# A change to a kernel

A Trainium2 kernel in raw Bass. Each change is traced through the code before it is run; then its result is given, and at the end why.

## The inputs

From the reference program:

~~~python
kernel_name = 'mk_prb_d1_jaxref_r4_4b6281'
~~~

The reference program's inputs, by name, type and shape:

~~~text
L0_attn_hidden_states: float32 [1, 2048, 512]
L0_attn_in_proj_w: float32 [2048, 512]
L0_attn_conv_w: float32 [1024, 4]
L0_attn_conv_b: float32 [1024]
L0_attn_x_proj_w: float32 [64, 1024]
L0_attn_dt_proj_w: float32 [1024, 32]
L0_attn_dt_proj_b: float32 [1024]
L0_attn_A: float32 [1024, 16]
L0_attn_D: float32 [1024]
L0_attn_out_proj_w: float32 [512, 1024]
L0_ffn_gate_w: float32 [64, 512]
L0_ffn_w_gate: float32 [64, 512, 352]
L0_ffn_w_up: float32 [64, 512, 352]
L0_ffn_w_down: float32 [64, 352, 512]
L0_ffn_sw_gate: float32 [512, 704]
L0_ffn_sw_up: float32 [512, 704]
L0_ffn_sw_down: float32 [704, 512]
~~~

## The kernel

This version passes the check below. Parts that the changes do not touch are left out, as marked.

~~~python
from contextlib import ExitStack
import concourse.bass as bass
from concourse import mybir
F32 = mybir.dt.float32
I32 = mybir.dt.int32
U32 = mybir.dt.uint32
ALU = mybir.AluOpType
ACT = mybir.ActivationFunctionType
AX = mybir.AxisListType.X
P = 128
T, H = 2048, 512
KH = H // P
CH = 512
NCH = T // CH
TJ = CH // P
DI, NS, RANK, TAPS = 1024, 16, 32, 4
ND = DI // P
STEPS = NCH * ND
E, TOPK, CAP, I = 64, 6, 64, 352
NP = E // 2
ISH = 704
NI = (ISH + P - 1) // P
ITAIL = ISH - (NI - 1) * P
IK = [(0, 128), (128, 128), (256, 96)]
XS = H + E
ROWS = T + CAP
# ... lines 27 to 33 stand in the diff
        def sb(name, shape, dt=F32):
            return ctx.enter_context(nc.sbuf_tensor(name, shape, dt))
        def ps(name, shape):
            return ctx.enter_context(nc.psum_tensor(name, shape, F32))
        def sem(name):
# ... lines 39 to 45 stand in the diff
        cb = sb("conv_b", [P, ND])
        stats = sb("ln_stats", [P, TJ, 6])
        mv = sb("ln_mean_var", [P, TJ, 2])
        vare = sb("ln_var_eps", [P, TJ])
        mhalf = sb("minus_half", [P, TJ])
        rstd = sb("ln_rstd", [P, TJ])
        xs = sb("xn_scores", [P, TJ, XS])
# ... lines 53 to 63 left out
        tioi = sb("token_rank_i", [P, NCH * TJ], I32)
        tio = sb("token_rank", [P, NCH * TJ])
# ... lines 66 to 70 left out
        V = sb("rank_T", [E, T])
        lst = sb("slot_rank", [E, CAP])
        lt1 = sb("slot_tmp1", [E, CAP])
        lt2 = sb("slot_tmp2", [E, CAP])
        lidx = sb("slot_token", [E, CAP])
        lid2 = sb("slot_token_pairs", [NP, 2 * CAP])
        xr = sb("conv_in", [P, ND, CH + TAPS - 1])
# ... lines 78 to 83 stand in the diff
        pS = ps("p_small", [P, CH])
        lg = pS[:, 0:TJ * E].rearrange("p (j e) -> p j e", j=TJ)
        pV = pS[0:E, :]
        pL_gather = pIn[0][:, 0:NP]
        pL_scatter = pIn[1][0:CAP, 0:E]
        s_x, s_w = sem("x_loaded"), sem("weights_loaded")
        s_const, s_ident = sem("constants_set"), sem("identity_set")
        s_var, s_rstd, s_xn = sem("var_ready"), sem("rstd_ready"), sem("xn_ready")
        s_xT, s_xnT = sem("xT_in_psum"), sem("xnT_ready")
        s_lps, s_lT, s_lg = sem("logitsT_in_psum"), sem("logitsT_ready"), sem("logits_in_psum")
        s_sh, s_ex, s_sc = sem("shift_ready"), sem("exp_ready"), sem("scores_ready")
        s_val, s_vps, s_V = sem("rank_ready"), sem("rankT_in_psum"), sem("rankT_ready")
# ... lines 96 to 133 stand in the diff
        @block.gpsimd
        def _(pool):
            pool.memset(zero[:, :], 0.0).then_inc(s_z, 1)
            pool.memset(ident[:, :], 0.0).then_inc(s_ident, 1)
# ... lines 138 to 142 left out
            pool.iota(tioi[:, :], [[-P, NCH * TJ]], base=T, channel_multiplier=-1).then_inc(s_const, 1)
            pool.iota(sioi[:, :], [[1, CAP]], base=0, channel_multiplier=0).then_inc(s_const, 1)
            pool.sem_inc(s_xns, 16)
            pool.sem_inc(s_xts, 16)
            pool.wait_ge(s_const, 1)
            with pool.Fori(0, NCH) as c:
# ... lines 149 to 151 left out
        def _(dve):
            dve.memset(xr[:, :, CH:CH + TAPS - 1], 0.0).then_inc(s_conv, ND)
# ... lines 154 to 157 left out
            PRE, PER = 3, TJ + TJ + 1 + 1 + 1 + TJ + TJ + 1 + TOPK + 1 + ND * (TAPS - 2)
            with dve.Fori(0, NCH) as c:
                done = [0]
                def chain(ins):
                    done[0] += 1
                    return ins.then_inc(s_dve, 1)
                def settled(apart=False):
                    dve.wait_ge(s_dve, PER * c + (PRE + done[0]))
                    if apart:
                        dve.sem_inc(s_past, 1)
                settled()
                dve.wait_ge(s_x, 32)
                for j in range(TJ):
                    chain(dve.bn_stats(stats[:, j, :], x[:, bass.ds(c * TJ + j, 1), :].rearrange("p a h -> p (a h)")))
# ... lines 172 to 181 left out
                def conv(d):
                    for k in range(TAPS - 1):
# ... lines 184 to 187 left out
                        ins = dve.scalar_tensor_tensor(acc[:, d % 2, :], xr[:, d, k:k + CH], cw[:, d, k:k + 1],
# ... lines 189 to 204 left out
                dve.sem_inc(s_past, 1)
# ... lines 206 to 208 left out
                for j in range(TJ):
                    chain(dve.max_index(ix[:, j, :], m8[:, j, :], xs[:, j, H:XS]))
# ... lines 211 to 220 left out
                dve.tensor_tensor(val[:, :, :], chosen[:, :, :],
                                  tio[:, bass.ds(c * TJ, TJ)].unsqueeze(2).to_broadcast([P, TJ, E]), ALU.mult).then_inc(s_val, 1)
# ... lines 223 to 225 left out
            base, n = PRE + PER * NCH, 0
            dve.wait_ge(s_V, NCH)
# ... lines 228 to 237 left out
            dve.scalar_tensor_tensor(lt2[:, :], lst[:, :], 0.0, lt1[:, :], ALU.is_gt, ALU.mult).then_inc(s_dve, 1)
            dve.wait_ge(s_dve, base + n + 2)
            dve.scalar_tensor_tensor(lidx[:, :], sio[:, :], float(T), lt2[:, :], ALU.add, ALU.subtract).then_inc(s_dve, 1)
# ... lines 241 to 245 left out
            dve.tensor_copy(gidx[:, NP:], pL_gather[:, 0:1]).then_inc(s_idx, 1)
            dve.tensor_copy(sidx[:, 1:], pL_scatter).then_inc(s_idx, 1)
            dve.tensor_copy(sidx[:, 0:1], pL_scatter[:, 0:1]).then_inc(s_idx, 1)
# ... lines 249 to 255 stand in the diff
                act.wait_ge(s_xT, c + 1)
                act.activation(xnT[:, :, bass.ds(c * CH, CH)], pT[:, :, :], ACT.Copy).then_inc(s_xnT, 1)
                act.wait_ge(s_lps, c + 1)
                act.activation(lT[:, :], pL[:, :], ACT.Copy).then_inc(s_lT, 1)
                act.wait_ge(s_halo, c + 1)
# ... lines 261 to 272 stand in the diff
                act.activation(ex[:, :, :], sh[:, :, :], ACT.Exp).then_inc(s_ex, 1)
                for d in range(2, ND):
# ... lines 275 to 308 stand in the diff
                pe.sem_inc(s_past, 1)
# ... lines 310 to 317 stand in the diff
                    ins = pe.transpose(pV[:, j * P:(j + 1) * P], val[:, j, :], ident[:, :])
                ins.then_inc(s_vps, 1)
                for d in range(ND):
                    pe.wait_ge(s_xt, ND * c + (d + 1))
# ... lines 322 to 327 stand in the diff
            pe.transpose(pL_gather, lid2[:, :], ident[0:NP, 0:NP])
            pe.transpose(pL_scatter, lidx[:, :], ident[0:E, 0:E]).then_inc(s_lps2, 1)
def stage2(nc, io, keep):
    with ExitStack() as ctx:
        def sb(name, shape, dt=F32):
            return ctx.enter_context(nc.sbuf_tensor(name, shape, dt))
        def ps(name, shape):
            return ctx.enter_context(nc.psum_tensor(name, shape, F32))
        def sem(name):
            return ctx.enter_context(nc.semaphore(name))
        xnT, ident, gidx, sidx = keep["xnT"], keep["ident"], keep["gidx"], keep["sidx"]
        Bb = sb("B_bcast", [P, NS, CH])
        Cb = sb("C_bcast", [P, NS, CH])
# ... lines 341 to 350 stand in the diff
        zr, zl = sb("dt_relu", [P, CH]), sb("dt_ln", [P, CH])
        dt = sb("dt", [P, 2, CH])
# ... lines 353 to 359 stand in the diff
        xg = sb("tokens_of_pair", [P, 2, XS])
        xgT = sb("tokens_T", [P, KH, P])
        sg = sb("silu_g", [P, I])
        hh = sb("expert_h", [P, I])
        hT = sb("expert_h_T", [P, len(IK), P])
        yo = sb("expert_y", [P, 2, H])
        wsc = sb("score_of_slot", [P, STEPS + 2])
        gi = sb("gather_rows", [P, 2], I32)
        si = sb("scatter_rows", [CAP, 2, 2], I32)
        hps = ps("p_state", [P, 2, GS, CH])
        pY = ps("p_y", [P, CH])
        pG, pU = ps("p_g", [P, CH]), ps("p_u", [P, CH])
        pM = ps("p_misc", [P, CH])
        s_par = sem("params_loaded")
        s_tile = [sem(f"tile_loaded{u}") for u in range(2)]
        s_B = [sem(f"B_loaded{q}") for q in range(4)]
        s_C = [sem(f"C_loaded{q}") for q in range(4)]
        s_wg, s_wu, s_wd = sem("w_gate_loaded"), sem("w_up_loaded"), sem("w_down_loaded")
        s_xg = [sem(f"tokens_gathered{u}") for u in range(2)]
        s_yz = sem("zero_rows_set")
        s_gi, s_si = sem("gather_rows_set"), sem("scatter_rows_set")
        s_sa, s_sb = sem("scattered_a"), sem("scattered_b")
        s_dtps, s_zr, s_za, s_ze, s_zl, s_dt, s_dtx = (sem("dt_in_psum"), sem("dt_relu_ready"), sem("dt_abs_ready"), sem("dt_exp_ready"),
# ... lines 383 to 390 stand in the diff
        s_yd, s_g, s_gst, s_c0 = sem("y_skip_ready"), sem("gated_ready"), sem("gated_stored"), sem("carry_cleared")
        wg_v = io["w_gate"].rearrange("n a (p k) i -> n p a k i", k=KH)
        wu_v = io["w_up"].rearrange("n a (p k) i -> n p a k i", k=KH)
        block = ctx.enter_context(nc.Block())
        @block.sync
        def _(sp):
            sp.dma_start(A[:, :, :], io["A"]).then_inc(s_par, 16)
            sp.dma_start(Dp[:, :], io["D"]).then_inc(s_par, 16)
            sp.dma_start(dtb[:, :], io["dt_b"]).then_inc(s_par, 16)
            def load_tile(c, d):
                u = d % 2
# ... lines 402 to 408 stand in the diff
            load_tile(0, 0)
            sp.sem_inc(s_gst, 32)
            with sp.Fori(0, NCH) as c:
                for d in range(ND):
                    i = ND * c + d
                    if d == 0:
                        for q in range(4):
                            sp.wait_ge(s_dbx, NG * ND * c + 2 * (q + 1))
                            load_bc(Bb, 0, c, q, s_B)
                            sp.wait_ge(s_hc, NG * ND * c + 2 * (q + 1))
                            load_bc(Cb, NS, c, q, s_C)
                    for w, w_v, s_used, s_loaded in ((wg, wg_v, s_gps, s_wg), (wu, wu_v, s_ups, s_wu)):
                        sp.wait_ge(s_used, i + 1)
                        sp.dma_start(w[:, :, :, :], w_v[i]).then_inc(s_loaded, 16)
                    sp.wait_ge(s_g, i + 1)
                    sp.dma_start(io["g_d"][i], gb[:, 1 - d % 2, :]).then_inc(s_gst, 16)
                    load_tile(c, d + 1)
            sp.wait_ge(s_g, STEPS + 1)
            sp.dma_start(io["g_d"][STEPS], gb[:, 1, :]).then_inc(s_gst, 16)
            sp.wait_ge(s_gst, 16 * (STEPS + 3))
            sp.wait_ge(s_tile[0], 64 * (STEPS // 2 + 1))
        @block.gpsimd
        def _(pool):
            pool.sem_inc(s_dbx, NG)
            pool.memset(yo[:, :, :], 0.0).then_inc(s_yz, 1)
            pool.iota(si[:, :, :], [[0, 2], [0, 2]], base=T, channel_multiplier=1).then_inc(s_si, 1)
            pool.wait_ge(s_yz, 1)
            pool.dma_start(io["moe_a"][T:ROWS, :], yo[0:CAP, 0, :]).then_inc(s_sa, 16)
            pool.dma_start(io["moe_b"][T:ROWS, :], yo[0:CAP, 0, :]).then_inc(s_sb, 16)
            def gather(n, u):
                pool.tensor_copy(gi[:, u:u + 1], gidx[:, n:n + 1] if isinstance(n, int) else gidx[:, bass.ds(n, 1)]).then_inc(s_gi, 1)
                pool.wait_ge(s_gi, n + 1)
                pool.sem_inc(s_past, 1)
                pool.indirect_dma_start(xg[:, u, :], None, io["xn_d"],
                                        bass.IndirectOffsetOnAxis(ap=gi[:, u:u + 1].bitcast(U32), axis=0)).then_inc(s_xg[u], 16)
            def scatter(n, u, last=False):
                pool.wait_ge(s_yo, n + 1)
                pool.wait_ge(s_sa, 16 * n + 16)
                pool.wait_ge(s_sb, 16 * n + 16)
                if not last:
                    for a in range(2):
                        at = n + NP * a
                        col = sidx[:, at:at + 1] if isinstance(n, int) else sidx[:, bass.ds(at, 1)]
                        pool.tensor_copy(si[:, 1 - u, a:a + 1], col).then_inc(s_si, 1)
                pool.wait_ge(s_si, 2 * n + (1 if last else 3))
                pool.sem_inc(s_past, 1)
                for a, (acc, s_s) in enumerate(((io["moe_a"], s_sa), (io["moe_b"], s_sb))):
                    pool.indirect_dma_start(acc, bass.IndirectOffsetOnAxis(ap=si[:, u, a:a + 1].bitcast(U32), axis=0),
                                            yo[CAP * a:CAP * a + CAP, u, :], None, compute_op=ALU.add).then_inc(s_s, 16)
            gather(0, 0)
            with pool.Fori(0, NCH) as c:
                with pool.Fori(0, ND // 2) as j:
                    for u in range(2):
                        i = ND * c + (2 * j + u)
                        pool.wait_ge(s_dtx, i + 1)
                        for g in range(NG):
                            if g % 2 == 0:
                                pool.wait_ge(s_B[g // 2], 16 * c + 16)
                            pool.wait_ge(s_scan, NG * i + (g + 1))
                            pool.tensor_tensor(dbx[:, g % 2, :, :], dtx[:, u, :].unsqueeze(1).to_broadcast([P, GS, CH]),
                                               Bb[:, GS * g:GS * g + GS, :], ALU.mult).then_inc(s_dbx, 1)
                            if g == GATHER_AT:
                                pool.wait_ge(s_xT, i + 1)
                                gather(i + 1, 1 - u)
                            if g == SCATTER_AT:
                                scatter(i, u)
            scatter(STEPS, 0)
            scatter(STEPS + 1, 1, last=True)
            pool.wait_ge(s_sa, 16 * (STEPS + 3))
            pool.wait_ge(s_sb, 16 * (STEPS + 3))
        @block.vector
        def _(dve):
# ... lines 481 to 487 stand in the diff
            def next_dt(n, u, half):
                dve.wait_ge(s_zl, n + 1)
                dve.tensor_tensor(dt[:, u, :], zr[:, :], zl[:, :], ALU.add).then_inc(s_dt, 1)
                dve.wait_ge(s_dt, n + 2)
                dve.wait_ge(s_tile[u], 64 * half)
                dve.tensor_tensor(dtx[:, u, :], dt[:, u, :], xt[:, u, :], ALU.mult).then_inc(s_dtx, 1)
            def skip_and_gate(n, u, d):
# ... lines 495 to 503 stand in the diff
                    for u in range(2):
                        i = ND * c + (2 * j + u)
                        half = ND // 2 * c + (j + 1)
                        for g in range(NG):
                            dve.wait_ge(s_dA, NG * i + (g + 1))
                            dve.wait_ge(s_dbx, NG * i + (NG + g + 1))
                            for s in range(GS):
                                n = GS * g + s
                                ins = dve.tensor_tensor_scan(
                                    hps[:, g % 2, s, :], hps[:, g % 2, s, :], dbx[:, g % 2, s, :],
                                    carry[:, bass.ds(i, 1), n:n + 1].rearrange("p a b -> p (a b)"), ALU.mult, ALU.add)
                            ins.then_inc(s_scan, 1)
                            dve.wait_ge(s_scan, NG * i + (g + 3))
                            dve.wait_ge(s_sum, NG * i + max(g, 1))
                            if g % 2 == 0:
# ... lines 519 to 536 stand in the diff
                act.wait_ge(s_dtps, n + 1)
                act.wait_ge(s_dt, n + 1)
                b = dtb[:, d:d + 1] if isinstance(d, int) else dtb[:, bass.ds(d, 1)]
                act.activation(zr[:, :], pM[:, :], ACT.Relu, bias=b)
                act.activation(zl[:, :], pM[:, :], ACT.Abs, bias=b).then_inc(s_za, 1)
                act.wait_ge(s_za, n + 1)
                act.activation(zl[:, :], zl[:, :], ACT.Exp, scale=-1.0).then_inc(s_ze, 1)
                act.wait_ge(s_ze, n + 1)
                act.activation(zl[:, :], zl[:, :], ACT.Ln, bias=1.0).then_inc(s_zl, 1)
            def weight_outputs(n, u):
                col = wsc[:, n:n + 1] if isinstance(n, int) else wsc[:, bass.ds(n, 1)]
                act.wait_ge(s_yps, n + 1)
                act.wait_ge(s_sa, 16 * n + 16)
                act.wait_ge(s_sb, 16 * n + 16)
                act.activation(yo[:, u, :], pG[:, :], ACT.Copy, scale=col).then_inc(s_yo, 1)
            def load_wd(n):
                for m, (at, k) in enumerate(IK):
                    act.dma_start(wd[0:k, :, m, :], io["w_down"][n][:, at:at + k, :].rearrange("a p h -> p a h")).then_inc(s_wd, 16)
            def take_hT(n):
                act.wait_ge(s_hTps, n + 1)
                act.activation(hT[:, :, :].rearrange("p m s -> p (m s)"), pU[:, 0:len(IK) * P], ACT.Copy).then_inc(s_hT, 1)
            softplus(0, 0)
            act.wait_ge(s_c0, 9)
            with act.Fori(0, NCH) as c:
                with act.Fori(0, ND // 2) as j:
                    for u in range(2):
                        i = ND * c + (2 * j + u)
                        d = 2 * j + u
                        def save_carry(row, g):
                            act.activation(carry[:, bass.ds(row, 1), GS * g:GS * g + GS].rearrange("p a b -> p (a b)"),
                                           hps[:, g % 2, :, CH - 1], ACT.Copy).then_inc(s_cry, 1)
                        act.wait_ge(s_dt, i + 2)
                        for g in range(NG):
                            act.wait_ge(s_hc, NG * i + (NG + g - 1))
                            if g < 2:
                                save_carry(i + (ND - 1), g + NG - 2)
                            else:
                                save_carry(i + ND, g - 2)
                            act.wait_ge(s_cry, NG * i + (g + 1))
                            for s in range(GS):
# ... lines 577 to 601 stand in the diff
            weight_outputs(STEPS + 1, 1)
        @block.tensor
        def _(pe):
            for s_free in (s_gps, s_ups, s_hTps, s_yps):
                pe.sem_inc(s_free, 1)
            pe.sem_inc(s_sum, 2)
            def dt_proj(n, u, half):
                pe.wait_ge(s_tile[u], 64 * half)
                pe.matmul(pM[:, :], wdt[:, u, :], ts[:, u, :], start=True, stop=True).then_inc(s_dtps, 1)
            def tokens_T(n, u, half):
                pe.wait_ge(s_xg[u], 16 * half)
                xgk = xg[:, u, 0:H].rearrange("s (p k) -> s k p", k=KH)
                for k in range(KH):
                    ins = pe.transpose(pM[:, k * P:(k + 1) * P], xgk[:, k, :], ident[:, :])
                ins.then_inc(s_xTps, 1)
            def gate_or_up(n, pX, w, s_w, s_done):
                pe.wait_ge(s_w, 16 * n + 16)
                for k in range(KH):
                    for a in range(2):
                        r = slice(CAP * a, CAP * a + CAP)
                        ins = pe.matmul(pX[r, 0:I], xgT[:, k, r], w[:, a, k, :], start=k == 0, stop=k == KH - 1)
                ins.then_inc(s_done, 1)
            def down(n):
                pe.wait_ge(s_hT, n + 1)
                pe.wait_ge(s_wd, 16 * len(IK) * (n + 1))
                for m, (at, k) in enumerate(IK):
                    for a in range(2):
                        r = slice(CAP * a, CAP * a + CAP)
                        ins = pe.matmul(pG[r, :], hT[0:k, m, r], wd[0:k, a, m, :], start=m == 0, stop=m == len(IK) - 1)
                ins.then_inc(s_yps, 1)
            dt_proj(0, 0, 1)
            pe.wait_ge(s_za, 1)
            tokens_T(0, 0, 1)
            pe.wait_ge(s_c0, 9)
            with pe.Fori(0, NCH) as c:
                with pe.Fori(0, ND // 2) as j:
                    for u in range(2):
                        i = ND * c + (2 * j + u)
                        half = ND // 2 * c + (j + 1)
                        def sum_states(g):
                            pe.wait_ge(s_hc, NG * i + (NG + g + 1))
                            if g == 0:
                                pe.wait_ge(s_yd, i + 1)
                            for s in range(GS):
                                ins = pe.matmul(pY[:, :], ident[:, :], hc[:, g % 3, s, :], start=g + s == 0, stop=g == NG - 1 and s == GS - 1)
                            ins.then_inc(s_sum, 1)
                        sum_states(0)
                        pe.wait_ge(s_xT, i + 1)
# ... lines 650 to 677 stand in the diff
    with ExitStack() as ctx:
        def sb(name, shape, dt=F32):
            return ctx.enter_context(nc.sbuf_tensor(name, shape, dt))
        def ps(name, shape):
            return ctx.enter_context(nc.psum_tensor(name, shape, F32))
        def sem(name):
            return ctx.enter_context(nc.semaphore(name))
        xnT = keep["xnT"]
        swg, swu = sb("sw_gate", [P, KH, ISH]), sb("sw_up", [P, KH, ISH])
        swd = sb("sw_down", [P, NI, H])
        wo = sb("w_out", [P, ND, H])
        gc = sb("gated_chunk", [P, ND, CH])
        xc, ma, mb = sb("x_chunk", [P, TJ, H]), sb("moe_a_chunk", [P, TJ, H]), sb("moe_b_chunk", [P, TJ, H])
        sg = sb("shared_silu", [P, 2, CH])
        hs = sb("shared_h", [P, NI, CH])
        res = sb("out_tile", [P, 2, H])
        pG = [ps(f"p_shared_g{b}", [P, CH]) for b in range(2)]
        pU = [ps(f"p_shared_u{b}", [P, CH]) for b in range(2)]
        pO = [ps(f"p_out{b}", [P, H]) for b in range(2)]
        s_w, s_gc, s_xc = sem("weights3_loaded"), sem("gated_loaded"), sem("residuals_loaded")
        s_gu, s_sg, s_hs, s_o = sem("shared_gu_in_psum"), sem("shared_silu_ready"), sem("shared_h_ready"), sem("out_in_psum")
        s_past = sem("wait_passed3")
        s_p1, s_base, s_res, s_st = sem("residual_part"), sem("residual_ready"), sem("out_ready"), [sem(f"out_stored{b}") for b in range(2)]
        tok = "(c j p) h -> c p j h"
        x_v = io["x"].rearrange(tok, p=P, j=TJ)
        ma_v, mb_v = (io[m][0:T, :].rearrange(tok, p=P, j=TJ) for m in ("moe_a", "moe_b"))
        out_v = io["out"].rearrange("(c j p) h -> c j p h", p=P, j=TJ)
        g_v = io["g_d"][1:STEPS + 1].rearrange("(c d) p t -> c p d t", d=ND)
# ... lines 706 to 708 left out
        def _(sp):
            sp.dma_start(swg[:, :, :], io["sw_gate"].rearrange("(k p) i -> p k i", p=P)).then_inc(s_w, 16)
            sp.dma_start(swu[:, :, :], io["sw_up"].rearrange("(k p) i -> p k i", p=P)).then_inc(s_w, 16)
            sp.dma_start(swd[:, 0:NI - 1, :], io["sw_down"][0:(NI - 1) * P, :].rearrange("(m p) h -> p m h", p=P)).then_inc(s_w, 16)
            sp.dma_start(swd[0:ITAIL, NI - 1, :], io["sw_down"][(NI - 1) * P:ISH, :]).then_inc(s_w, 16)
            sp.dma_start(wo[:, :, :], io["w_out"]).then_inc(s_w, 16)
            for b in range(2):
                sp.sem_inc(s_st[b], 16)
# ... lines 717 to 751 left out
        def _(act):
            with act.Fori(0, NCH) as c:
                for m, n in enumerate(rows):
                    act.wait_ge(s_gu, NI * c + (m + 1))
                    act.wait_ge(s_hs, NI * c + (m + 1))
                    act.activation(sg[0:n, m % 2, :], pG[m % 2][0:n, :], ACT.Silu).then_inc(s_sg, 1)
        @block.tensor
        def _(pe):
            pe.sem_inc(s_o, 1)
            pe.wait_ge(s_w, 80)
            with pe.Fori(0, NCH) as c:
                for m, n in enumerate(rows):
                    pe.wait_ge(s_hs, NI * c + (m + 1))
                    pe.sem_inc(s_past, 1)
                    for pX, w in ((pG, swg), (pU, swu)):
                        for k in range(KH):
                            ins = pe.matmul(pX[m % 2][0:n, :], w[:, k, m * P:m * P + n], xnT[:, k, bass.ds(c * CH, CH)],
                                            start=k == 0, stop=k == KH - 1)
                    ins.then_inc(s_gu, 1)
                pe.wait_ge(s_gc, 16 * c + 16)
                for j in range(TJ):
# ... lines 773 to 781 left out
                    for m, n in enumerate(rows):
                        ins = pe.matmul(pO[j % 2][:, :], hs[0:n, m, t], swd[0:n, m, :], start=False, stop=m == NI - 1)
                    ins.then_inc(s_o, 1)
def layer_kernel(nc, io):
    with ExitStack() as ctx:
        keep = {
            "xnT": ctx.enter_context(nc.sbuf_tensor("xn_T", [P, KH, T], F32)),
            "ident": ctx.enter_context(nc.sbuf_tensor("identity", [P, P], F32)),
            "gidx": ctx.enter_context(nc.sbuf_tensor("gather_lists", [P, NP + 1], I32)),
            "sidx": ctx.enter_context(nc.sbuf_tensor("scatter_lists", [CAP, E + 1], I32)),
        }
        with ExitStack() as first:
            keep["ssm"] = first.enter_context(nc.sbuf_tensor("x_proj_out", [E, T], F32))
# ... lines 795 to 797 left out
def kernel(**inputs):
    import numpy as np
    import concourse.bacc as bacc
    from concourse.bass_utils import run_bass_kernel_spmd
# ... lines 802 to 816 stand in the diff
        "w_dt": np.concatenate([wdt, wdt[:1]]),
        "dt_b": np.concatenate([dtb, dtb[:, :1]], axis=1),
        "A": tiled(v["A"]),
        "D": np.concatenate([col(v["D"])] * 2, axis=1),
        "w_out": tiled(v["out_proj_w"].T),
        "w_router": tiled(v["gate_w"].T),
        "w_gate": pairs(v["w_gate"]), "w_up": pairs(v["w_up"]),
        "w_down": np.concatenate([pairs(v["w_down"])[:1], pairs(v["w_down"])]),
        "sw_gate": v["sw_gate"], "sw_up": v["sw_up"], "sw_down": v["sw_down"],
    }
# ... lines 827 to 833 stand in the diff
    layer_kernel(nc, io)
    r = run_bass_kernel_spmd(nc, [{f"in_{k}": a for k, a in arrays.items()}], core_ids=[0])
    return r.results[0]["out"].reshape(1, T, H)
~~~

## The check

Each version is built for the chip and then run in the instruction-level simulator with its race detector on. The run must end, and the outputs must be finite and agree with the reference within bounds. A version can fail by a data race, a semaphore race, a deadlock, NaN or inf, wrong values, a read of memory that it has not written, or a refusal by the build. The simulator fills memory that was never written with NaN and refuses most reads of bytes that still belong to an earlier tile.

## Change 1, to the kernel above

~~~diff
--- before.py
+++ after.py
@@ -27,7 +27,9 @@
 GS = 2
 NG = NS // GS
 EPS = 1e-5
-GATHER_AT, SCATTER_AT = 1, 4
+GATHER_AT, SCATTER_AT = 1, 5
+SKIP_AT, NEXT_DT_AT, HH_AT = 1, 6, 7
+TOKENS_AT, WEIGHT_AT, SILU_AT, SOFTPLUS_AT = 1, 3, 5, 6
 assert NP == STEPS
 def stage1(nc, io, keep):
     with ExitStack() as ctx:
@@ -39,7 +41,7 @@
             return ctx.enter_context(nc.semaphore(name))
         xnT, ssm, ident, gidx, sidx = keep["xnT"], keep["ssm"], keep["ident"], keep["gidx"], keep["sidx"]
         x = sb("x_in", [P, NCH * TJ, H])
-        win = sb("w_in_x", [P, KH, DI])
+        win = sb("w_in", [P, KH, 2 * DI])
         wgate = sb("w_router", [P, KH, E])
         wxp = sb("w_x_proj", [P, ND, E])
         cw = sb("conv_w", [P, ND, TAPS])
@@ -78,6 +80,7 @@
         acc = sb("conv_acc", [P, 2, CH])
         xt = sb("conv_out", [P, ND, CH])
         zero = sb("zeros", [P, XS])
+        sz = sb("silu_gate", [P, 2, CH])
         pT = ps("p_xT", [P, KH, CH])
         pL = ps("p_logits_ssm", [E, CH])
         pIn = [ps(f"p_in{b}", [P, CH]) for b in range(2)]
@@ -96,38 +99,56 @@
         s_in, s_acc, s_conv, s_xt = sem("in_proj_in_psum"), sem("conv_first_tap"), sem("conv_done"), sem("conv_out_ready")
         s_sps, s_ssm = sem("ssm_in_psum"), sem("ssm_ready")
         s_xns, s_xts, s_bcs = sem("xn_stored"), sem("xt_stored"), sem("bc_stored")
+        s_win = sem("w_in_loaded")
+        s_zps, s_sz, s_szs = sem("gate_in_psum"), sem("silu_gate_ready"), [sem(f"silu_gate_stored{b}") for b in range(2)]
         s_z, s_zd = sem("zeros_set"), sem("zeros_stored")
         s_dve, s_halo = sem("vector_chain"), sem("halo_moved")
         s_past = sem("wait_passed")
         s_lid, s_lps2, s_idx = sem("lists_ready"), sem("lists_in_psum"), sem("lists_stored")
+        order = [("x", 0), ("x", 1)]
+        for d in range(2, ND):
+            order += [("x", d)] + ([("gate", d - 2)] if d - 2 < ND // 2 else [])
+        order += [("gate", d) for d in range(ND // 2, ND)]
+        bank = {tile: n % 2 for n, tile in enumerate(order)}
         xn_v = io["xn_d"][0:T, :].rearrange("(c j p) h -> c p j h", p=P, j=TJ)
         block = ctx.enter_context(nc.Block())
         @block.sync
         def _(sp):
             sp.dma_start(x[:, 0:TJ, :], io["x"][0:CH, :].rearrange("(j p) h -> p j h", p=P)).then_inc(s_x, 16)
-            sp.dma_start(win[:, :, :], io["w_in_x"]).then_inc(s_w, 16)
             sp.dma_start(wgate[:, :, :], io["w_router"]).then_inc(s_w, 16)
             sp.dma_start(wxp[:, :, :], io["w_x_proj"]).then_inc(s_w, 16)
             sp.dma_start(cw[:, :, :], io["conv_w"]).then_inc(s_w, 16)
             sp.dma_start(cb[:, :], io["conv_b"]).then_inc(s_w, 16)
             sp.wait_ge(s_x, 16)
+            sp.dma_start(win[:, :, :], io["w_in"]).then_inc(s_win, 16)
             sp.dma_start(x[:, TJ:, :], io["x"][CH:T, :].rearrange("(j p) h -> p j h", p=P)).then_inc(s_x, 16)
             sp.wait_ge(s_z, 1)
             sp.dma_start(io["xn_d"][T:ROWS, :], zero[0:CAP, :]).then_inc(s_zd, 16)
             sp.dma_start(io["xt_d"][STEPS], zero[:, 0:CH]).then_inc(s_zd, 16)
+            sp.dma_start(io["sz_d"][STEPS], zero[:, 0:CH]).then_inc(s_zd, 16)
             sp.dma_start(io["ts_d"][NCH], zero[0:RANK, 0:CH]).then_inc(s_zd, 16)
             with sp.Fori(0, T // P) as n:
                 sp.dma_start(io["moe_a"][bass.ds(n * P, P), :], zero[:, 0:H]).then_inc(s_zd, 16)
                 sp.dma_start(io["moe_b"][bass.ds(n * P, P), :], zero[:, 0:H]).then_inc(s_zd, 16)
+            for b in range(2):
+                sp.sem_inc(s_szs[b], 16)
             with sp.Fori(0, NCH) as c:
+                def store_gates(tiles):
+                    for d in tiles:
+                        sp.wait_ge(s_sz, ND * c + (ND + d + 1))
+                        sp.dma_start(io["sz_d"][ND * c + d], sz[:, d % 2, :]).then_inc(s_szs[d % 2], 16)
                 sp.wait_ge(s_sc, c + 1)
                 sp.dma_start(xn_v[c], xs[:, :, :]).then_inc(s_xns, 16)
+                store_gates(range(ND // 2))
                 sp.wait_ge(s_xt, ND * c + ND)
                 sp.dma_start(io["xt_d"][0:STEPS].rearrange("(c d) p t -> c p d t", d=ND)[c], xt[:, :, :]).then_inc(s_xts, 16)
                 sp.wait_ge(s_ssm, c + 1)
                 sp.dma_start(io["ts_d"][c], ssm[0:RANK, bass.ds(c * CH, CH)]).then_inc(s_bcs, 16)
                 sp.dma_start(io["bc_d"][:, bass.ds(c * CH, CH)], ssm[RANK:E, bass.ds(c * CH, CH)]).then_inc(s_bcs, 16)
-            sp.wait_ge(s_zd, 16 * (3 + 2 * T // P))
+                store_gates(range(ND // 2, ND))
+            for b in range(2):
+                sp.wait_ge(s_szs[b], 16 * (STEPS // 2 + 1))
+            sp.wait_ge(s_zd, 16 * (4 + 2 * T // P))
             sp.wait_ge(s_xns, 16 * (NCH + 1))
             sp.wait_ge(s_xts, 16 * (NCH + 1))
             sp.wait_ge(s_bcs, 32 * NCH)
@@ -249,7 +270,8 @@
             dve.wait_ge(s_idx, 4)
         @block.scalar
         def _(act):
-            act.wait_ge(s_w, 80)
+            act.wait_ge(s_w, 64)
+            act.sem_inc(s_sz, ND)
             with act.Fori(0, NCH) as c:
                 act.wait_ge(s_conv, ND * c + ND)
                 act.activation(xr[:, :, 0:TAPS - 1], xr[:, :, CH:CH + TAPS - 1], ACT.Copy).then_inc(s_halo, 1)
@@ -261,12 +283,16 @@
                 act.wait_ge(s_xts, 16 * c + 16)
                 def first_tap(d):
                     act.wait_ge(s_in, ND * c + d + 1)
-                    act.activation(xr[:, d, TAPS - 1:], pIn[d % 2][:, :], ACT.Copy)
-                    act.activation(acc[:, d % 2, :], pIn[d % 2][:, :], ACT.Identity, bias=cb[:, d:d + 1],
+                    act.activation(xr[:, d, TAPS - 1:], pIn[bank["x", d]][:, :], ACT.Copy)
+                    act.activation(acc[:, d % 2, :], pIn[bank["x", d]][:, :], ACT.Identity, bias=cb[:, d:d + 1],
                                    scale=cw[:, d, TAPS - 1:TAPS]).then_inc(s_acc, 1)
                 def silu(d):
                     act.wait_ge(s_conv, ND * c + (ND + d + 1))
                     act.activation(xt[:, d, :], acc[:, d % 2, :], ACT.Silu).then_inc(s_xt, 1)
+                def silu_gate(d):
+                    act.wait_ge(s_zps, ND * c + (d + 1))
+                    act.wait_ge(s_szs[d % 2], 8 * ND * c + 16 * (d // 2 + 1))
+                    act.activation(sz[:, d % 2, :], pIn[bank["gate", d]][:, :], ACT.Silu).then_inc(s_sz, 1)
                 first_tap(0)
                 first_tap(1)
                 act.wait_ge(s_sh, c + 1)
@@ -275,34 +301,44 @@
                     silu(d - 2)
                     act.wait_ge(s_xt, ND * c + (d - 1))
                     first_tap(d)
+                    if d - 2 < ND // 2:
+                        silu_gate(d - 2)
                 silu(ND - 2)
                 silu(ND - 1)
                 act.wait_ge(s_vps, c + 1)
                 act.activation(V[:, bass.ds(c * CH, CH)], pV, ACT.Copy).then_inc(s_V, 1)
                 act.wait_ge(s_sps, c + 1)
                 act.activation(ssm[:, bass.ds(c * CH, CH)], pL[:, :], ACT.Copy).then_inc(s_ssm, 1)
+                for d in range(ND // 2, ND):
+                    silu_gate(d)
         @block.tensor
         def _(pe):
             pe.wait_ge(s_ident, 2)
-            pe.wait_ge(s_w, 80)
             with pe.Fori(0, NCH) as c:
                 for j in range(TJ):
                     pe.wait_ge(s_xn, TJ * c + (j + 1))
                     for k in range(KH):
                         ins = pe.transpose(pT[:, k, j * P:(j + 1) * P], xs[:, j, k * P:(k + 1) * P], ident[:, :])
                 ins.then_inc(s_xT, 1)
+                pe.wait_ge(s_w, 64)
                 pe.wait_ge(s_xnT, c + 1)
                 pe.sem_inc(s_past, 1)
                 for k in range(KH):
                     ins = pe.matmul(pL[:, :], wgate[:, k, :], xnT[:, k, bass.ds(c * CH, CH)], start=k == 0, stop=k == KH - 1)
                 ins.then_inc(s_lps, 1)
-                def in_proj(d):
-                    if d >= 2:
-                        pe.wait_ge(s_acc, ND * c + (d - 1))
+                pe.wait_ge(s_win, 16)
+                def in_proj(d, half="x"):
+                    n = order.index((half, d))
+                    was, e = order[n - 2]
+                    if was == "gate":
+                        pe.wait_ge(s_sz, ND * c + (e + 1 if n < 2 else ND + e + 1))
+                    else:
+                        pe.wait_ge(s_acc, ND * c + (e + 1))
+                    at = d * P if half == "x" else DI + d * P
                     for k in range(KH):
-                        ins = pe.matmul(pIn[d % 2][:, :], win[:, k, d * P:(d + 1) * P], xnT[:, k, bass.ds(c * CH, CH)],
+                        ins = pe.matmul(pIn[n % 2][:, :], win[:, k, at:at + P], xnT[:, k, bass.ds(c * CH, CH)],
                                         start=k == 0, stop=k == KH - 1)
-                    ins.then_inc(s_in, 1)
+                    ins.then_inc(s_in if half == "x" else s_zps, 1)
                 in_proj(0)
                 in_proj(1)
                 pe.wait_ge(s_lT, c + 1)
@@ -310,8 +346,8 @@
                 for j in range(TJ):
                     ins = pe.transpose(lg[:, j, :], lT[:, j * P:(j + 1) * P], ident[0:E, 0:E])
                 ins.then_inc(s_lg, 1)
-                for d in range(2, ND):
-                    in_proj(d)
+                for half, d in order[2:-ND // 2]:
+                    in_proj(d, half)
                 pe.wait_ge(s_val, c + 1)
                 pe.sem_inc(s_past, 1)
                 for j in range(TJ):
@@ -322,6 +358,8 @@
                     pe.sem_inc(s_past, 1)
                     ins = pe.matmul(pL[:, :], wxp[:, d, :], xt[:, d, :], start=d == 0, stop=d == ND - 1)
                 ins.then_inc(s_sps, 1)
+                for d in range(ND // 2, ND):
+                    in_proj(d, "gate")
                 pe.wait_ge(s_V, c + 1)
                 pe.wait_ge(s_ssm, c + 1)
             pe.wait_ge(s_lid, 2)
@@ -341,10 +379,10 @@
         wg = sb("w_gate_pair", [P, 2, KH, I])
         wu = sb("w_up_pair", [P, 2, KH, I])
         wd = sb("w_down_pair", [P, 2, len(IK), H])
-        wz = sb("w_in_gate", [P, 2, KH, P])
         wdt = sb("w_dt", [RANK, 2, P])
         ts = sb("ts_tile", [RANK, 2, CH])
         xt = sb("xt_tile", [P, 2, CH])
+        sz = sb("silu_gate_tile", [P, 2, CH])
         A = sb("A_par", [P, ND, NS])
         Dp = sb("D_par", [P, 2 * ND])
         dtb = sb("dt_bias", [P, ND + 1])
@@ -353,7 +391,6 @@
         dtx = sb("dt_x", [P, 2, CH])
         dbx = sb("dB_x", [P, 2, GS, CH])
         hc = sb("h_times_C", [P, 3, GS, CH])
-        sz = sb("silu_gate", [P, CH])
         yd = sb("y_skip", [P, CH])
         gb = sb("y_gated", [P, 2, CH])
         carry = sb("state_carry", [P, ND + STEPS, NS])
@@ -383,8 +420,8 @@
                                                  sem("dt_ln_ready"), sem("dt_ready"), sem("dtx_ready"))
         s_dbx, s_dA, s_scan, s_hc, s_sum, s_cry = (sem("dbx_ready"), sem("dA_ready"), sem("scan_done"), sem("hc_ready"),
                                                    sem("hc_summed"), sem("carry_saved"))
-        s_xTps, s_xT, s_zps, s_sz, s_gps, s_ups, s_sg, s_hh, s_hTps, s_hT, s_yps, s_yo = (
-            sem("tokensT_in_psum"), sem("tokensT_ready"), sem("gate_in_psum"), sem("silu_gate_ready"),
+        s_xTps, s_xT, s_gps, s_ups, s_sg, s_hh, s_hTps, s_hT, s_yps, s_yo = (
+            sem("tokensT_in_psum"), sem("tokensT_ready"),
             sem("expert_g_in_psum"), sem("expert_u_in_psum"), sem("silu_g_ready"), sem("h_ready"), sem("hT_in_psum"), sem("hT_ready"),
             sem("expert_y_in_psum"), sem("expert_y_ready"))
         s_past = sem("wait_passed2")
@@ -402,7 +439,7 @@
                 sp.dma_start(wdt[:, u, :], io["w_dt"][d]).then_inc(s_tile[u], 16)
                 sp.dma_start(ts[:, u, :], io["ts_d"][c + d // ND]).then_inc(s_tile[u], 16)
                 sp.dma_start(xt[:, u, :], io["xt_d"][ND * c + d]).then_inc(s_tile[u], 16)
-                sp.dma_start(wz[:, u, :, :], io["w_in_g"][d]).then_inc(s_tile[u], 16)
+                sp.dma_start(sz[:, u, :], io["sz_d"][ND * c + d]).then_inc(s_tile[u], 16)
             def load_bc(dst, first, c, q, s_q):
                 rows = io["bc_d"][first + 4 * q:first + 4 * q + 4, bass.ds(c * CH, CH)]
                 sp.dma_start(dst[:, 4 * q:4 * q + 4, :], rows.unsqueeze(0).to_broadcast([P, 4, CH])).then_inc(s_q[q], 16)
@@ -481,7 +518,7 @@
             dve.sem_inc(s_scan, 2)
             dve.sem_inc(s_hc, NG)
             dve.sem_inc(s_dt, 1)
-            for t in (carry[:, :, :], hps[:, :, :, :], pY[:, :], pG[:, :], pU[:, :], hT[:, :, :], wsc[:, :], xt[:, 1, :], sz[:, :]):
+            for t in (carry[:, :, :], hps[:, :, :, :], pY[:, :], pG[:, :], pU[:, :], hT[:, :, :], wsc[:, :], xt[:, 1, :], sz[:, 1, :]):
                 dve.memset(t, 0.0).then_inc(s_c0, 1)
             dve.wait_ge(s_c0, 9)
             dve.wait_ge(s_par, 48)
@@ -495,9 +532,8 @@
                 dve.wait_ge(s_sum, NG * n + 2)
                 dve.scalar_tensor_tensor(yd[:, :], xt[:, u, :], Dp[:, d], pY[:, :], ALU.mult, ALU.add).then_inc(s_yd, 1)
                 dve.wait_ge(s_yd, n + 1)
-                dve.wait_ge(s_sz, n + 1)
                 dve.wait_ge(s_gst, 16 * n + 16)
-                dve.tensor_tensor(gb[:, u, :], yd[:, :], sz[:, :], ALU.mult).then_inc(s_g, 1)
+                dve.tensor_tensor(gb[:, u, :], yd[:, :], sz[:, u, :], ALU.mult).then_inc(s_g, 1)
             next_dt(0, 0, 1)
             with dve.Fori(0, NCH) as c:
                 with dve.Fori(0, ND // 2) as j:
@@ -519,18 +555,17 @@
                                 dve.wait_ge(s_C[g // 2], 16 * c + 16)
                             dve.tensor_tensor(hc[:, g % 3, :, :], hps[:, g % 2, :, :], Cb[:, GS * g:GS * g + GS, :],
                                               ALU.mult).then_inc(s_hc, 1)
-                            if g == 0:
+                            if g == SKIP_AT:
                                 skip_and_gate(i, 1 - u, bass.ds(2 * j + (u + ND - 1), 1))
-                            if g == 6:
+                            if g == HH_AT:
                                 dve.wait_ge(s_sg, i + 1)
                                 dve.wait_ge(s_ups, i + 2)
                                 dve.tensor_tensor(hh[:, :], sg[:, :], pU[:, 0:I], ALU.mult).then_inc(s_hh, 1)
-                            if g == 4:
+                            if g == NEXT_DT_AT:
                                 next_dt(i + 1, 1 - u, half + u)
             skip_and_gate(STEPS, 1, bass.ds(2 * ND - 1, 1))
         @block.scalar
         def _(act):
-            act.sem_inc(s_sz, 1)
             act.preload_act_table_set("natural_log_exp_and_others")
             act.wait_ge(s_par, 48)
             def softplus(n, d):
@@ -577,25 +612,22 @@
                                 ins = act.activation(hps[:, g % 2, s, :], dt[:, u, :], ACT.Exp,
                                                      scale=A[:, bass.ds(d, 1), GS * g + s:GS * g + s + 1].rearrange("p a b -> p (a b)"))
                             ins.then_inc(s_dA, 1)
-                            if g == 1:
+                            if g == TOKENS_AT:
                                 act.wait_ge(s_xTps, i + 1)
                                 for a in range(2):
                                     r = slice(CAP * a, CAP * a + CAP)
                                     act.activation(wsc[r, bass.ds(i + 2, 1)], xg[r, u, bass.ds(i + (H + NP * a), 1)], ACT.Copy)
                                 act.activation(xgT[:, :, :].rearrange("p k s -> p (k s)"), pM[:, :], ACT.Copy).then_inc(s_xT, 1)
-                            if g == 2:
+                            if g == WEIGHT_AT:
                                 weight_outputs(i, u)
                                 take_hT(i)
                                 load_wd(i)
-                            if g == 3:
-                                softplus(i + 1, d + 1)
-                            if g == 5:
-                                act.wait_ge(s_zps, i + 1)
-                                act.wait_ge(s_g, i + 1)
-                                act.activation(sz[:, :], pM[:, :], ACT.Silu).then_inc(s_sz, 1)
+                            if g == SILU_AT:
                                 act.wait_ge(s_gps, i + 2)
                                 act.activation(sg[:, :], pG[:, 0:I], ACT.Silu).then_inc(s_sg, 1)
                                 act.preload_act_table_set("natural_log_exp_and_others")
+                            if g == SOFTPLUS_AT:
+                                softplus(i + 1, d + 1)
             weight_outputs(STEPS, 0)
             take_hT(STEPS)
             load_wd(STEPS)
@@ -650,28 +682,23 @@
                         pe.wait_ge(s_yo, i + 1)
                         gate_or_up(i, pG, wg, s_wg, s_gps)
                         sum_states(1)
+                        sum_states(2)
                         dt_proj(i + 1, 1 - u, half + u)
-                        sum_states(2)
+                        sum_states(3)
                         pe.wait_ge(s_hT, i + 1)
                         gate_or_up(i, pU, wu, s_wu, s_ups)
-                        sum_states(3)
+                        sum_states(4)
+                        sum_states(5)
                         pe.wait_ge(s_za, i + 2)
-                        for k in range(KH):
-                            ins = pe.matmul(pM[:, :], wz[:, u, k, :], xnT[:, k, bass.ds(c * CH, CH)], start=k == 0, stop=k == KH - 1)
-                            if k == 1:
-                                sum_states(4)
-                        ins.then_inc(s_zps, 1)
-                        sum_states(5)
+                        tokens_T(i + 1, 1 - u, half + u)
                         sum_states(6)
                         sum_states(7)
+                        pe.wait_ge(s_sg, i + 1)
+                        down(i)
                         pe.wait_ge(s_hh, i + 1)
                         for m, (at, n) in enumerate(IK):
                             ins = pe.transpose(pU[0:n, m * P:(m + 1) * P], hh[:, at:at + n], ident[:, :])
                         ins.then_inc(s_hTps, 1)
-                        pe.wait_ge(s_sz, i + 2)
-                        tokens_T(i + 1, 1 - u, half + u)
-                        pe.wait_ge(s_sg, i + 1)
-                        down(i)
             pe.wait_ge(s_yo, STEPS + 1)
             down(STEPS)
 def stage3(nc, io, keep):
@@ -802,15 +829,13 @@
     v = {k.split("_", 2)[2]: np.asarray(a) for k, a in inputs.items()}
     tiled = lambda a: np.ascontiguousarray(a.reshape(-1, P, a.shape[-1]).transpose(1, 0, 2))
     wi = v["in_proj_w"]
-    wz = np.stack([tiled(wi[DI + d * P:DI + (d + 1) * P].T) for d in range(ND)])
     wdt = np.ascontiguousarray(v["dt_proj_w"].T.reshape(RANK, ND, P).transpose(1, 0, 2))
     col = lambda a: np.ascontiguousarray(a.reshape(ND, P).T)
     dtb = col(v["dt_proj_b"])
     pairs = lambda a: np.stack([a[:NP], a[NP:]], axis=1)
     arrays = {
         "x": v["hidden_states"].reshape(T, H),
-        "w_in_x": tiled(wi[:DI].T),
-        "w_in_g": np.concatenate([wz, wz[:1]]),
+        "w_in": tiled(wi.T),
         "conv_w": tiled(v["conv_w"]),
         "conv_b": col(v["conv_b"]),
         "w_x_proj": tiled(v["x_proj_w"].T),
@@ -827,7 +852,7 @@
     arrays = {k: np.ascontiguousarray(a) for k, a in arrays.items()}
     nc = bacc.Bacc("TRN2", target_bir_lowering=False, num_devices=1)
     io = {k: nc.dram_tensor(f"in_{k}", a.shape, F32, kind="ExternalInput").ap() for k, a in arrays.items()}
-    for name, shape in (("xn_d", (ROWS, XS)), ("moe_a", (ROWS, H)), ("moe_b", (ROWS, H)), ("xt_d", (STEPS + 1, P, CH)),
+    for name, shape in (("xn_d", (ROWS, XS)), ("moe_a", (ROWS, H)), ("moe_b", (ROWS, H)), ("xt_d", (STEPS + 1, P, CH)), ("sz_d", (STEPS + 1, P, CH)),
                         ("g_d", (STEPS + 1, P, CH)), ("bc_d", (2 * NS, T)), ("ts_d", (NCH + 1, RANK, CH))):
         io[name] = nc.dram_tensor(name, shape, F32, kind="Internal").ap()
     io["out"] = nc.dram_tensor("out", (T, H), F32, kind="ExternalOutput").ap()
~~~

### Trace

1. Diff in order.
- Constants: `SCATTER_AT` 4→5; new `SKIP_AT`, `NEXT_DT_AT`, `HH_AT`, `TOKENS_AT`, `WEIGHT_AT`, `SILU_AT`, `SOFTPLUS_AT`.
- Stage 1 memory: `win` becomes `[P, KH, 2*DI]`; new `sz [P,2,CH]`; new `s_win`, `s_zps`, `s_sz`, `s_szs[2]`; table `order`, `bank`.
- SP: `s_w` gets 4 DMAs, `win` goes to `s_win`; gate tiles are stored to `sz_d`; final counts change.
- ACT: waits for 64; `silu_gate` reads `pIn`; gates 4..7 come after the `ssm` copy.
- PE: `in_proj` covers both halves; four gate projections follow x_proj.
- Stage 2: `wz` and the in-kernel gate matmul go, `sz` is loaded with the tile; `pM`, `pG`, `pU` work is reordered; `s_zps` and its `s_sz` go.
- Host: `w_in` whole, `sz_d` as DRAM.

2. Space. `win` adds 16 KiB and `sz` 4 KiB in stage 1. Large printed items: `xnT` 32, `ssm` 8, `x` 32, `win` 32, `xs` 9, `V` 8, `xr` 16.1, `acc` 4, `xt` 16, `sz` 4, `zero` 2.3, weights 3 KiB: about 167 KiB. Some declarations are left out, so the exact total cannot be formed; their names suggest small tiles, against about 208 KiB. Stage 2 loses 4 KiB and gains 2 KiB. PSUM in stage 1 is still 4+1+2+1 = 8 banks.

3. Weight loads. `s_w` receives 4×16 = 64, and ACT and PE wait for 64. `win` is read after `pe.wait_ge(s_win, 16)`, with a single DMA on that semaphore. DVE reads `cw` in `conv`; its opening lines are left out, so any wait there is not visible.

4. The schedule. `order` is x0,x1,x2,g0,x3,g1,x4,g2,x5,g3,x6,x7,g4,g5,g6,g7, 16 entries. `-ND // 2` is -4, so `order[2:-4]` is x2..x7 with g0..g3. Banks: x2→0, g0→1, x3→0, g3→1, x6→0, x7→1, g4→0, g5→1, g6→0, g7→1. ACT reads through `bank[...]`, which matches PE's `n % 2`.

5. Is each bank free before reuse inside the loop? At n=3 (g0) the previous user is x1: `s_acc >= 8c+2`. At n=5 (g1) it is g0: `s_sz >= 8c+9`; with the start value 8, that is exactly g0's increment. At n=11 (x7) it is g3: 8c+12. At n=12 it is x6: `s_acc` 8c+7. At n=14 it is g4: 8c+13. At c=0, n=0 and 1 need 7 and 8, met by `act.sem_inc(s_sz, ND)`. At c=1 they need 15 and 16, g6 and g7 of chunk 0. The look-back by two closes every reuse within the loop.

6. Does the `sz` buffer hold? ACT's gate d waits for `s_szs[d%2] >= 64c + 16*(d//2+1)`: d=0 needs 16 (initial), d=2 needs 32 (store of g0), and at c=1, d=0 needs 80 = 16+4×16. The next store of a parity follows that wait, so only one DMA per semaphore is in flight. The end count is 16×17: 16 stores plus the initial one.

7. Can stage 1 lock up? ACT consumes x2,g0,x3,g1,… in PE's order. Gate 2 needs g0's store, which SP issues after `s_sc`; the place of the scores among DVE's convolutions is left out, although `max_index` reads the scores before `val`. Gate 6 needs g4's store, issued after `s_xt` and `s_ssm`, both already given by ACT. No cycle shows in the printed lines.

8. Who else touches `pIn`? `pL_gather = pIn[0][:, 0:NP]` and `pL_scatter = pIn[1][0:CAP, 0:E]`. After the loop PE runs `pe.transpose(pL_gather, ...)` and `pe.transpose(pL_scatter, ...)`. Before the change, the last ACT read of `pIn` was `first_tap(7)`, earlier in ACT's order than the V and ssm copies, so `pe.wait_ge(s_V, c + 1)` and `pe.wait_ge(s_ssm, c + 1)` covered it. Is that still so?

9. At c=3 ACT runs: V copy (`s_V`=4), ssm copy (`s_ssm`=4), then `silu_gate(4)`…`silu_gate(7)`. PE issues g4, g5, then g6 after `s_sz >= 37` (g4 read) and g7 after 38 (g5 read). Then it waits for `s_V >= 4`, `s_ssm >= 4`, `s_lid >= 2`, and transposes into banks 0 and 1. The reads of g6 in bank 0 and g7 in bank 1 give `s_sz` = 39 and 40. PE waits for neither after the loop; the wait for them is the one at n=0 and 1 of a next chunk, which does not exist after c=3.

10. Could `s_lid` bring the order indirectly? The list work on DVE starts at `dve.wait_ge(s_V, NCH)`, given by ACT before the gates. Lines up to `s_lid` are left out, but they are unchanged, and `s_sz`, `s_szs`, `s_zps` are new in stage 1, so no unchanged line can wait on them. ACT increments nothing else after gates 4..7. SP's waits on `s_szs` follow the loop and SP signals nothing after them. No path leads from `silu_gate(6)` or `silu_gate(7)` to the transposes.

11. The list work takes DVE some time, so the reads would probably finish first, but nothing enforces it. A late ACT would read a bank partly overwritten by the transposes, and the Trainium skill's PSUM page says a TensorE write and a ScalarE read in one bank and quadrant must be kept apart by a semaphore. DVE's copies from `pL_gather` and `pL_scatter` share those banks with the same unordered ACT reads.

12. Stage 2 tile. `load_tile` puts `sz` under `s_tile[u]`, still 4×16 = 64 per tile. `skip_and_gate(i, 1-u)` reads `sz` of step i-1, whose tile was waited for in `next_dt`. The refill of that parity follows `s_g >= i+1`, given by that gate. For i=0 `sz[:, 1, :]` is zeroed under `s_c0`, still 9 items.

13. Stage 2 `pM`: tokens(i) are read at g=1 (`s_xT`), then dt_proj(i+1), read by softplus at g=6 (`s_za` i+2), then `tokens_T(i+1)`. `pG`: silu at g=5 before `down(i)` by `s_sg >= i+1`; the weighting at g=3 before the gate matmul by `s_yo`. `pU`: hT taken at g=3, up matmul, `hh` at g=7, then transposes after `s_hh`. DVE at g=7 needs `s_sum >= 8i+7`, reached with start value 2 after `sum_states(4)`, which comes before PE waits for `s_za`. At g=1 the skip needs `s_sum >= 8i+2`, already there, and PE's first sum waits for its `s_yd`. No stall and no lost order there.

14. Weighing. Banks and counts inside the loops hold. The fault lies at the loop's exit: the last two gate reads of `pIn[0]` and `pIn[1]` are unordered with the list transposes on every schedule, since the ordering is absent rather than late. It comes in stage 1, before stage 2 starts. Values would probably be right by timing, so the forecast is a data race report on PSUM.

Verdict before the run: it fails with a data race (chance of passing: 8 in 100).

### Result

The version failed with a data race.

~~~text
PsumBankConflict: PSUM bank conflict (core 0): PE WRITE(p_in0) and the earlier Activation READ(p_in0) both use PSUM bank 5, partitions 0-31, and nothing orders them: the earlier instruction is Activation instruction #151 and engine PE is only synchronized with Activation instructions through #150.
Prior Instruction I-663 : ACT Activation wait:S[silu_gate_stored0]>=R[Activation_tmp_660] out=[dt.float32@silu_gate_set:[[1024, 128], [1, 512]]] in=[dt.float32@p_in0_set:[[512, 128], [1, 512]], 0, 1, 0] func=ActivationFunctionType.Silu  update:S[silu_gate_ready]++1
Current Instruction I-892 :  PE Matmult wait:S[lists_ready]>=2 out=[dt.float32@p_in0_set:[[512, 128], [1, 32]]] in=[dt.float32@identity_set:[[128, 32], [1, 32]], dt.float32@slot_token_pairs_set:[[128, 32], [1, 128]]] start_tensor_calc=True stop_tensor_calc=True is_transpose=True tile_size=(32, 128) tile_position=(0, 0) 
~~~

## Trying a fix

Steps 8 to 11 found this. Activation instruction #151 is the silu reading `p_in0` (d = 6); PE I-892, `pL_gather`, waits only for `lists_ready` and knows Activation through #150. `pL_scatter` has the same gap in `pIn[1]`. PE must wait for `s_sz` at 8 + 32 = 40.

~~~diff
--- before.py
+++ after.py
@@ -363,4 +363,5 @@
                 pe.wait_ge(s_V, c + 1)
                 pe.wait_ge(s_ssm, c + 1)
+            pe.wait_ge(s_sz, ND * (NCH + 1))
             pe.wait_ge(s_lid, 2)
             pe.transpose(pL_gather, lid2[:, :], ident[0:NP, 0:NP])
~~~

The count 40 is the initial 8 plus 32 gates, so both banks are read before either transpose, and DVE's copies follow through `s_lps2`. ACT's last gates need only PE's earlier projections and SP's stores, so the wait can end. No memory is added. The remaining risk is a second fault in stage 2's reordered `pM`, `pG` and `pU` work, which the failed run never reached; recounting its waits shows none. Chance of passing: 88 in 100.

The patched version failed with a data race.

~~~text
RaceCondition: Single-core race (core 0)
WRITE(h_times_C) without proper synchronization with prior op READ(h_times_C) which is PE instruction #443, but this WRITE is only synchronized with PE instructions through #442.
Prior Instruction I-2667 :  PE Matmult wait:S[hc_ready]>=R[PE_tmp_2664] out=[dt.float32@p_y_set:[[512, 128], [1, 512]]] in=[dt.float32@h_times_C_set+1024:[[3072, 128], [1, 512]], dt.float32@identity_set:[[128, 128], [1, 128]]] start_tensor_calc=False stop_tensor_calc=False tile_size=(128, 128) tile_position=(0, 0) 
Current Instruction I-1727 : DVE TensorTensor wait:S[hc_summed]>=R[DVE_tmp_1677] out=[dt.float32@h_times_C_set+1024:[[3072, 128], [1, 1024]]] in=[dt.float32@p_state_set+1024:[[2048, 128], [1, 1024]], dt.float32@C_bcast_set+1024:[[8192, 128], [1, 1024]]] op=AluOpType.mult  update:S[hc_ready]++1
~~~

### A second try, on top of the first

The `p_in0` fault is gone; the run reached stage 2 and shows a second fault it hid, which step 13 missed. PE #443 reads `h_times_C` slot 1; DVE I-1727 writes that slot, but knows PE only through #442. `hc` has three slots, so `hc[:, 1]` at g = 1 replaces g = 7 of the preceding step. That sum brings `s_sum` to 2 + 8i, while `max(g, 1)` asks for 8i + 1. Before, `skip_and_gate` at g = 0 waited for 8i + 2 first; `SKIP_AT = 1` moved it behind the write. For g = 0 slot 0 needs 8i + 1, and from g = 3 on 8i + g is exact; g = 2 needs less than it asks. The product itself must ask for 8i + 2 at g = 1, which keeps `SKIP_AT`.

~~~diff
--- before.py
+++ after.py
@@ -552,5 +552,5 @@
                             ins.then_inc(s_scan, 1)
                             dve.wait_ge(s_scan, NG * i + (g + 3))
-                            dve.wait_ge(s_sum, NG * i + max(g, 1))
+                            dve.wait_ge(s_sum, NG * i + max(g, min(g + 1, 2)))
                             if g % 2 == 0:
                                 dve.wait_ge(s_C[g // 2], 16 * c + 16)
~~~

The thresholds become 8i + 1, 2, 2, 3 to 7, so each `hc` slot is summed before its overwrite. At i = 0 the initial 2 satisfies g = 1. Later, sum 7 of the preceding step needs products already made and nothing that follows the product at g = 1, and the skip waits for the same count right afterwards, so no new lockup arises. A recount of `dt`, `pM`, `pG`, `pU`, `xg` and `hT` finds no other displaced wait, but stage 2's tail and stage 3 have not been shown to run. Chance of passing: 88 in 100.

The patched version passed the check.

The pass confirms both waits; the patched version was not run on a chip. It cures both faults. The first try's "recounting its waits shows none" was false: g = 1 asked for 8i + 1. Its claim that DVE's copies follow through `s_lps2` rests on left-out lines. The g = 1 product now waits for exactly the sum that frees its slot. Both list transposes wait for both last gates, although `pL_gather` in bank 0 needs only gate 6, count 39. The `pIn[1]` pair was not tested alone.

## Why change 1 failed

The deciding rule for `pIn` is the Trainium skill's PSUM rule: accesses of two engines to one bank and quadrant need a semaphore between them. Before the change the V and ssm copies came after ACT's last read of `pIn`, so their increments covered it.

The second fault rests on the write-after-read rule for a rotating buffer that one engine writes and another reads: a write must come after a wait that covers the slot's last reader, here a wait for the count that this reader brings. That wait may stand at the write or earlier in the same engine's order. The skip at g = 0 used to supply that count.

A chip could be harmed too. For PSUM, the skill gives wrong read data and a collision error when such accesses overlap; for `hc`, an early write would put new products into the old sum. Whether either pair would overlap in time is not run.

The trace in hindsight. The forecast was right for the first fault. Steps 8 to 10 decided it. The close of step 13 ("no lost order there") is false, and with it step 14's "Banks and counts inside the loops hold": the `hc` slot at g = 1 had lost its wait. Step 13's "already there" for 8i + 2 at the skip is false too for i above 0: no earlier wait on DVE asks for more than 8i + 1, and sum 7 of the preceding step may still be open. The first run stopped in stage 1 and could not show this; the run of the first try did.

Step 9's recount holds: 37 and 38 before g6 and g7, 39 and 40 from their reads. The first message settles the doubt of step 10 for bank 0. The `pIn[1]` pair with gate 7 and the DVE reads of step 11 are not named in it. The same single wait covers the transpose into `pIn[1]`, and the DVE reads too if the left-out lines before them wait for `s_lps2`.

Step 2 (space), step 3 (`cw` on DVE) and step 7 (DVE order) rested partly on left-out lines; the patched version's pass shows no failure from them.

To carry over. When a change appends new reads of a PSUM bank after the increments that used to close a loop, check each access after the loop that aliases the bank: the look-back wait of the next trip does not exist after the last one. When it moves a block that contains waits, check which later reads and writes in that engine's order relied on them.
